# A change to a kernel

A Trainium2 kernel in Tile. Each change is traced through the code before it is run; then its result is given, and at the end why.

## The inputs

From the reference program:

~~~python
kernel_name = 'mk_conv_attn_hybrid_d2_conv_nhwc256_362c03'
~~~

The reference program's inputs, by name, type and shape:

~~~text
x: float32 [1, 64, 64, 256]
L0_conv_W1: float32 [256, 256, 1, 1]
L0_conv_W3: float32 [256, 256, 3, 3]
L0_conv_W5: float32 [256, 256, 5, 5]
L0_conv_Wdw: float32 [768, 1, 3, 3]
L0_conv_Wproj: float32 [256, 256, 1, 1]
L0_conv_temperature: float32 [8, 1, 1]
L1_attn_in_proj_w: float32 [2, 1024, 256]
L1_attn_conv_w: float32 [2, 512, 4]
L1_attn_conv_b: float32 [2, 512]
L1_attn_x_proj_w: float32 [2, 48, 512]
L1_attn_dt_proj_w: float32 [2, 512, 16]
L1_attn_dt_proj_b: float32 [2, 512]
L1_attn_A_log: float32 [2, 512, 16]
L1_attn_Dp: float32 [2, 512]
L1_attn_out_proj_w: float32 [2, 256, 512]
L1_attn_ln_g: float32 [256]
L1_attn_ln_b: float32 [256]
L1_attn_w1: float32 [512, 256]
L1_attn_b1: float32 [512]
L1_attn_w2: float32 [256, 512]
L1_attn_b2: float32 [256]
L1_ffn_Wr: float32 [256, 8]
L1_ffn_br: float32 [8]
L1_ffn_W1: float32 [8, 256, 512]
L1_ffn_b1: float32 [8, 512]
L1_ffn_W2: float32 [8, 512, 256]
L1_ffn_b2: float32 [8, 256]
L1_ffn_gamma: float32 [256]
L1_ffn_beta: float32 [256]
~~~

## The kernel

This version passes the check below. Parts that the changes do not touch are left out, as marked.

~~~python
from contextlib import ExitStack
import concourse.bass as bass
import concourse.tile as tile
from concourse import mybir
from concourse._compat import with_exitstack
from concourse.masks import make_identity
FP = mybir.dt.float32
BF = mybir.dt.bfloat16
I32 = mybir.dt.int32
U32 = mybir.dt.uint32
AF = mybir.ActivationFunctionType
ALU = mybir.AluOpType
# ... lines 13 to 15 left out
P = 128
H = W = 64
NT = H * W
C = 256
CT = C // P
N = 512
NCH = NT // N
NB = NT // P
ROWS = N // W
# ... lines 25 to 28 left out
ET = DI // P
DS = 16
# ... lines 31 to 35 left out
ORDERED = {getattr(mybir.EngineType, e) for e in ("PE", "Activation", "DVE", "Pool", "SP")}
_FIELDS = [("wdw", 54), ("temp", 2)]
# ... lines 38 to 46 left out
def step(gen, n=1):
    for _ in range(n):
        if gen is None or next(gen, StopIteration) is StopIteration:
            return False
    return True
def drain(gen):
    while step(gen):
        pass
# ... lines 55 to 74 left out
def layer_norm(cx, pool, new_psum, src, dst, mul=None, rest=0, centred=False):
    nc = cx.nc
    xc = src
    if not centred:
        ps = new_psum()
        for t in range(CT):
            nc.tensor.matmul(ps, cx.mean_mat, src[:, t, :], start=t == 0, stop=t == CT - 1)
        yield "DVE"
        xc = pool.tile([P, CT, N], FP, name="ln_xc", tag="ln_xc", bufs=1)
        nc.vector.tensor_tensor(xc, src, ps[:, None, :].to_broadcast([P, CT, N]), ALU.subtract)
    yield "ACT"
    nc.scalar.activation(dst, xc, AF.Square)
    yield "PE"
    ps = new_psum()
    for t in range(CT):
        nc.tensor.matmul(ps, cx.mean_mat, dst[:, t, :], start=t == 0, stop=t == CT - 1)
# ... lines 91 to 97 left out
    for at in range(1 + rest):
# ... lines 99 to 103 left out
    for at in range(1 + rest):
        yield "POOL" if at == rest else "DMA"
    (mul or nc.vector).tensor_tensor(dst, xc, rstd[:, None, :].to_broadcast([P, CT, N]), ALU.mult)
    yield "ACT"
def fast_norm(cx, pool, new_psum, src, dst, centred=False):
    nc = cx.nc
    xc = src
    if not centred:
        ps = new_psum()
        for t in range(CT):
            nc.tensor.matmul(ps, cx.mean_mat, src[:, t, :], start=t == 0, stop=t == CT - 1)
        xc = pool.tile([P, CT, N], FP, name="ln_xc", tag="ln_xc", bufs=1)
        nc.vector.tensor_tensor(xc, src, ps[:, None, :].to_broadcast([P, CT, N]), ALU.subtract)
    nc.scalar.activation(dst, xc, AF.Square)
    few = pool.tile([P, N // P], FP, name="ln_few", tag="ln_few", bufs=1)
    ps = new_psum()
    for j in range(N // P):
        for t in range(CT):
            nc.tensor.matmul(
                ps[:, j : j + 1], dst[:, t, P * j : P * j + P], cx.mean_mat[:, 0:1], start=t == 0, stop=t == CT - 1
            )
    nc.scalar.activation(few, ps[:, 0 : N // P], AF.Identity, bias=cx.eps)
    nc.gpsimd.tensor_tensor(few, few, cx.minus_half, ALU.pow)
    diag = pool.tile([P, N], FP, name="ln_rstd", tag="ln_rstd", bufs=1)
    for j in range(N // P):
        nc.vector.tensor_scalar(diag[:, P * j : P * j + P], cx.ident, few[:, j : j + 1], float(C), ALU.mult, ALU.mult)
# ... lines 130 to 136 stand in the diff
    TX = W // 4
    with ExitStack() as ctx:
        one = ctx.enter_context(tc.tile_pool(name="a_one", bufs=1))
        up = ctx.enter_context(tc.tile_pool(name="a_u", bufs=3))
# ... lines 141 to 146 stand in the diff
        for t in range(CT):
            for b in range(4):
                nc.sync.dma_start(
                    out=place[4 * t + b][:, 0 : 16 * W], in_=xT[P * t : P * t + P, 16 * W * b : 16 * W * (b + 1)]
                )
        xpad = one.tile([P, H + 4, CT, 4, TX + 1], FP, name="xpad")
        nc.gpsimd.memset(xpad[:, 0:2], 0.0)
        nc.gpsimd.memset(xpad[:, H + 2 : H + 4], 0.0)
        nc.gpsimd.memset(xpad[:, 2 : H + 2, :, 0:2, 0], 0.0)
        nc.gpsimd.memset(xpad[:, 2 : H + 2, :, 2:4, TX], 0.0)
        pads = [one.tile([P, HR + 10, 6, TX], FP, name=f"pad{i}") for i in range(2)]
        for pad in pads:
            nc.gpsimd.memset(pad[:, :, 0, 0], 0.0)
            nc.gpsimd.memset(pad[:, :, 5, TX - 1], 0.0)
        edges = {k: one.tile([P, 9, 6, TX], FP, name=f"edge{i}") for i, k in enumerate((0, 1, "q"))}
        out_t = one.tile([P, 4 * N], FP, name="out_t")
        wq = one.tile([P, CT, C], FP, name="wq")
        for t in range(CT):
            nc.sync.dma_start(out=wq[:, t, :], in_=w1[t, 0, :, 0, :])
        heads = one.tile([P, 4], FP, name="heads")
        nc.vector.tensor_reduce(heads, cx.ident.rearrange("p (a b) -> p a b", b=32), AX.X, ALU.add)
        wdw = one.tile([P, 54], FP, name="wdw_s")
        for kind, f in ((0, 1.0), (1, -1.0 / 6.0), (2, -2.0 / 9.0)):
            nc.vector.tensor_scalar(wdw[:, 18 * kind : 18 * kind + 18], cx.col("wdw", 18 * kind, 18), f, None, ALU.mult)
        KS = {"k": 3, "v": 5}
# ... lines 172 to 180 stand in the diff
            r = pool.tile([P, 5, C], FP, name="wr", tag=tag)
            nc.gpsimd.dma_start(out=r[:, 0:n, :], in_=RAW[kind][co, :, :, dy, :].rearrange("x p c -> p x c"))
            return r
        def weights(kind, co, dy, r):
            s = tp.tile([P, 2, C], FP, name="wx", tag="t")
            x, y = s[:, 0, :], s[:, 1, :]
            w = [r[:, i, :] for i in range(KS[kind])]
            def pair(i):
                o = tp.tile([P, 2, C], FP, name="wo", tag="t")
                return o, lambda: [
                    nc.gpsimd.dma_start(out=UD[kind][co][i + v - 1][:, dy, :], in_=o[:, v, :]) for v in range(2)
                ]
            o, store = pair(1)
            plus(x, w[0], w[2])
            if kind == "v":
# ... lines 196 to 198 left out
            plus(o[:, 1, :], x, y if kind == "v" else w[1], ALU.subtract)
            store()
            yield
            for i in (3, 5) if kind == "v" else (3,):
                o, store = pair(i)
                w_ = w if i == 3 else w[::-1]
                if kind == "k":
                    madd(x, w_[2], 4.0, w_[0])
                    odd = w_[1]
                else:
                    madd(x, w_[4], 4.0, w_[2])
                    madd(y, w_[3], 4.0, w_[1])
                    madd(x, x, 4.0, w_[0])
                    odd = y
                madd(o[:, 0, :], odd, 2.0, x)
# ... lines 214 to 220 stand in the diff
            xr = xpad[:, HR * half + o : HR * half + o + n].rearrange("p r t s e -> p (r t) s e")
            d = []
            for i in range(8 if kind == "v" else 6):
                c = i if kind == "v" else i + 1
                d.append(xr[:, :, c % 4, c // 4 : c // 4 + TX])
            def at_place(i):
                return place[i][:, 0 : n * CT * TX].rearrange("p (r j) -> p r j", j=TX)
# ... lines 228 to 233 stand in the diff
                pe, pf, pa = free[:3]
                del free[:3]
                e, f, x = at_place(pe), at_place(pf), at_place(pa)
                if a == 1 and kind == "v":
                    plus(e, d[2], d[6])
                    plus(f, d[1], d[5])
                    yield True
                    madd(e, d[4], -4.25, e)
                    madd(f, d[3], -4.25, f)
                elif a == 1:
                    madd(e, d[2], -4.0, d[4])
                    madd(f, d[1], -4.0, d[3])
                elif a == 3 and kind == "v":
                    madd(e, d[6], 4.0, d[2])
                    madd(f, d[5], 4.0, d[1])
# ... lines 249 to 251 left out
                elif a == 3:
# ... lines 253 to 264 left out
                elif a == 3:
# ... lines 266 to 270 left out
                free.append(pe)
# ... lines 272 to 274 left out
            while len(free) < 2:
                yield False
            pe, pf = free[:2]
            del free[:2]
# ... lines 279 to 300 left out
        jobs = [
# ... lines 302 to 304 left out
        at = {"load": 0, "job": 0, "used": 0}
        def feed(depth=3):
            while at["job"] < len(jobs):
                while at["load"] < min(at["job"] + 3, len(jobs)):
                    (kind, half, t), i = jobs[at["load"]]
                    if kind != "q":
                        if (kind, t) not in ready:
                            break
                        u = us[at["load"]] = up.tile([P, 5, C], FP, name="u", tag="u")
                        outer = {0: 0, PTS[kind][-1]: KS[kind] - 1}
                        nc.sync.dma_start(
                            out=u[:, 0 : KS[kind], :],
                            in_=RAW[kind][t, outer[i]] if i in outer else UD[kind][t][i - 1],
                        )
                    at["load"] += 1
                n = at["job"]
                (kind, half, t), i = jobs[n]
                if n - at["used"] >= depth or n >= at["load"] or (kind != "q" and (kind, half, i) not in V):
                    return
                ps = ms[n] = pcv.tile([P, N], FP, name="cv", tag="cv")
                if kind == "q":
                    r, s = 2 + HR * half + 16 * (i // 2), 2 - 2 * (i % 2)
                    for ci in range(CT):
                        nc.tensor.matmul(
                            ps.rearrange("p (h s j) -> p h s j", s=2, j=TX), wq[:, t, P * ci : P * ci + P],
                            xpad[:, r : r + 16, ci, s : s + 2, i % 2 : i % 2 + TX], start=ci == 0, stop=ci == CT - 1,
                        )
                else:
                    k, u, v = KS[kind], us.pop(n), V[kind, half, i]
                    for dy in range(k):
                        for ci in range(CT):
                            nc.tensor.matmul(
# ... lines 337 to 342 stand in the diff
            while at["used"] not in ms:
                assert step_fill()
# ... lines 345 to 350 stand in the diff
            return ms.pop(n)
        def rows4(x):
            return x.rearrange("p (r j) -> p r j", j=TX)
        def transform_out(kind, pad, r0):
            p, q, r, m = [rows4(out_t[:, N * i : N * i + N]) for i in range(4)]
            y = [pad[:, r0 : r0 + HR, 1 + i, :] for i in range(4)]
            def pair(a, b):
                one_, two = product(), product()
                c = tp.tile([P, N], FP, name="c", tag="t")
                nc.scalar.copy(c, two)
                plus(a, rows4(one_), rows4(c))
                plus(b, rows4(one_), rows4(c), ALU.subtract)
            f = ((-0.25, -0.5, -1.0, -2.0),) if kind == "k" else (
                (-1 / 80, -1 / 40, -1 / 20, -1 / 10), (-1 / 10, -1 / 20, -1 / 40, -1 / 80)
            )
            pair(p, q)
            yield
            for n, fs in enumerate(f):
                pair(r, m)
                madd(y[1], m, fs[1], y[1] if n else q)
                madd(y[2], r, fs[2], y[2] if n else p)
                madd(q, m, fs[3], q)
                madd(p, r, fs[0], p)
                yield
            lo, hi = (-1.5, -6.0) if kind == "k" else (4.5, -4.5)
            madd(y[0], rows4(product()), lo, p)
            madd(y[3], rows4(product()), hi, q)
            sides(pad, r0)
            yield
        def sides(pad, r0):
            nc.scalar.copy(pad[:, r0 : r0 + HR, 0, 1:TX], pad[:, r0 : r0 + HR, 4, 0 : TX - 1])
            nc.scalar.copy(pad[:, r0 : r0 + HR, 5, 0 : TX - 1], pad[:, r0 : r0 + HR, 1, 1:TX])
        def depthwise(kind, half, t, pad):
            row0, n = (LAG, H - LAG) if half else (0, LAG)
            ch = {"q": 0, "k": CT, "v": 2 * CT}[kind] + t
            dst = accp.tile([P, (H - LAG) * W], FP, name="acc", tag="acc")
            def piece(b, tap):
                dy, dx = divmod(tap, 3)
                m = n // 2
                return (
                    dst[:, m * W * b : m * W * (b + 1)].rearrange("p (h w) -> p h w", w=W),
                    pad[:, m * b + dy : m * b + dy + m, dx : dx + 4, :].rearrange("p h s j -> p h (s j)"),
                    wdw[:, 9 * ch + tap : 9 * ch + tap + 1],
                )
            for b in range(2):
                o, src, w_ap = piece(b, 0)
                nc.scalar.activation(o, src, AF.Copy, scale=w_ap)
# ... lines 398 to 403 stand in the diff
                    turn(dst, t, row0 * W // P, n * W // P // 2 * b, n * W // P // 2)
# ... lines 405 to 410 stand in the diff
            chunks = rows_left[:3]
            del rows_left[:3]
            busy[:] = chunks
            if not chunks:
                return
            ps = pms.tile([P, N], FP, name="ps", tag="ps0")
            for j, (a, _, _, _) in enumerate(chunks):
                sq = tp.tile([P, N], FP, name="sq", tag="t")
                nc.scalar.activation(sq, a, AF.Square)
                for i in range(N // P):
                    nc.tensor.matmul(
                        ps[:, 16 * j + 4 * i : 16 * j + 4 * i + 4], sq[:, P * i : P * i + P], heads,
                        start=True, stop=True,
                    )
            later(lambda: norm_inverse(chunks, ps))
        def norm_inverse(chunks, ps):
            n = 16 * len(chunks)
            rn = rp.tile([P, 48], FP, name="rn", tag="rn")
            nc.vector.tensor_scalar(rn[:, 0:n], ps[:, 0:n], 1e-24, None, ALU.max)
            nc.scalar.activation(rn[:, 0:n], rn[:, 0:n], AF.Sqrt)
            nc.vector.reciprocal(rn[:, 0:n], rn[:, 0:n])
            back = []
            for j in range(len(chunks)):
                x = tp.tile([P, 16, 32], FP, name="rx", tag="t")
                nc.scalar.copy(x, rn[:, 16 * j : 16 * j + 16, None].to_broadcast([P, 16, 32]))
                x = x.rearrange("p (i h) c -> p i (h c)", h=4)
                back.append(pms.tile([P, N], FP, name="ps", tag=f"ps{j}"))
                for i in range(N // P):
                    nc.tensor.matmul(back[j][:, P * i : P * i + P], x[:, i, :], cx.ident, start=True, stop=True)
            later(lambda: norm_apply(chunks, back))
        def norm_apply(chunks, back):
            for (a, kind, t, c), ps in zip(chunks, back):
                if kind == "q":
                    nc.vector.scalar_tensor_tensor(a, ps, temp[:, t : t + 1], a, ALU.mult, ALU.mult)
                    s = tp.tile([P, N], FP, name="qo", tag="t")
                    nc.scalar.copy(
                        s.rearrange("p (h j r) -> p h r j", j=TX, r=4), a.rearrange("p (h r j) -> p h r j", r=4, j=TX)
                    )
                    a = s
                else:
                    plus(a, a, ps, ALU.mult)
                nc.gpsimd.dma_start(out=(qd if kind == "q" else kd)[t][:, N * c : N * c + N], in_=a)
            norm_sums()
        def turn(acc, t, at0, b0, n):
            for g in range(b0, b0 + n, 4):
                m = min(4, b0 + n - g)
                ps = pms.tile([P, 4, P], FP, name="tr", tag="tr")
                for i in range(m):
                    nc.tensor.transpose(ps[:, i, :], acc[:, P * (g + i) : P * (g + i + 1)], cx.ident)
                s = tp.tile([P, 4, P], FP, name="vs", tag="t")
                nc.scalar.copy(s[:, 0:m, :], ps[:, 0:m, :])
                nc.gpsimd.dma_start(out=vd[t][:, at0 + g : at0 + g + m, :], in_=s[:, 0:m, :])
        rows_left, busy, events, clock = [], [], [], [0]
        def later(f, lag=1):
            events.append((clock[0] + lag, f))
        def tick():
            clock[0] += 1
            due = [f for n, f in events if n <= clock[0]]
            events[:] = [(n, f) for n, f in events if n > clock[0]]
            for f in due:
                f()
        with tc.manual_schedule(engines=ORDERED):
            raw = [load_raw("k", 0, dy, accp, "acc") for dy in range(2)] + [load_raw("k", 0, 2)]
# ... lines 474 to 484 left out
            ps = pms.tile([P, N], FP, name="ps", tag="ps0")
# ... lines 486 to 492 left out
            ps = pms.tile([P, N], FP, name="ps", tag="ps1")
# ... lines 494 to 498 left out
            def normalise(b):
                for t in range(CT):
                    x = place[4 * t + b][:, 0 : 16 * W].rearrange("p (h j r) -> p h r j", j=TX, r=4)
                    for s in range(2):
                        out = xpad[:, 2 + 16 * b : 18 + 16 * b, t, 2 - 2 * s : 4 - 2 * s, s : s + TX]
# ... lines 504 to 508 left out
                        else:
                            nc.scalar.activation(
                                out, x_s, AF.Identity, scale=grstd[:, t : t + 1], bias=gbias[:, t : t + 1]
# ... lines 512 to 517 left out
            for _ in range(2):
                step(first)
            normalise(3)
            def all_weights(pieces):
                r = load_raw(*pieces[0])
                for n, p in enumerate(pieces):
                    yield from (True for _ in weights(*p, r))
# ... lines 525 to 528 left out
            fills = [
                first, all_weights([("k", 1, dy) for dy in range(3)]), inputs("k", 1),
                all_weights([("v", 0, dy) for dy in range(5)]), inputs("v", 0),
                all_weights([("v", 1, dy) for dy in range(5)]), inputs("v", 1),
            ]
            pure = fills[1::2]
            def step_fill():
                held = False
                for f in list(fills):
                    if held and f not in pure:
                        continue
                    r = next(f, None)
                    if r:
                        return True
                    if r is None:
                        fills.remove(f)
# ... lines 545 to 556 stand in the diff
                    nc.gpsimd.memset(pad[:, 0, :, :], 0.0)
                if kind == "q":
                    def evacuate():
                        for i in range(4):
                            r = r0 + 16 * (i // 2)
                            nc.scalar.copy(
                                pad[:, r : r + 16, 1 + 2 * (i % 2) : 3 + 2 * (i % 2), :],
                                product().rearrange("p (h s j) -> p h s j", s=2, j=TX),
                            )
                        sides(pad, r0)
                        yield
                    main, groups = evacuate(), 1
                else:
                    main, groups = transform_out(kind, pad, r0), len(PTS[kind]) // 2
                for g in range(groups):
                    step(main)
                    feed()
# ... lines 574 to 587 stand in the diff
class Early:
    def __init__(self, cx, pool, w_in, w_x, w_dt):
        nc = self.nc = cx.nc
        self.cx, self.pool = cx, pool
        self.win = pool.tile([P, CT, 2 * DI], FP, name="win0")
        nc.sync.dma_start(out=self.win, in_=w_in[0])
        self.wx = pool.tile([P, ET, DR + 2 * DS], FP, name="wx0")
        nc.sync.dma_start(out=self.wx, in_=w_x[0])
        self.wdt = pool.tile([32 + DR, DI], FP, name="wdt")
        for d in range(2):
            nc.sync.dma_start(out=self.wdt[32 * d : 32 * d + DR, :], in_=w_dt[d])
        self.taps = pool.tile([P, ET * 4, P], FP, name="taps0")
        diagonals(cx, self.taps, 0)
    def new_u(self):
        return self.pool.tile([P, CT, N], FP, name="u", tag="u")
# ... lines 603 to 605 left out
        nc, cx = self.nc, self.cx
# ... lines 607 to 643 left out
def attention_phase(cx, early, xT, wproj, qd, kd, vd, x1d, ud):
    nc, tc = cx.nc, cx.tc
    with ExitStack() as ctx:
# ... lines 647 to 661 left out
        def load_kv(t):
            for b in range(0, NB, 8):
                nc.sync.dma_start(out=kS[:, t, P * b : P * b + 8 * P], in_=kd[t][:, P * b : P * b + 8 * P])
                nc.sync.dma_start(out=vT[:, b : b + 8, P * t : P * t + P], in_=vd[t][:, b : b + 8, :])
        def pair():
            return psc.tile([P, 2, N], FP, name="sc", tag="sc")
        def load_q(c):
            q_t = qp.tile([P, CT, N], FP, name="q", tag="q")
            for t in range(CT):
                nc.sync.dma_start(out=q_t[:, t, :], in_=qd[t][:, N * c : N * c + N])
            return q_t
        def project(c, oT):
            xr = tl.tile([P, CT, N], FP, name="xr", tag="xr")
            nc.sync.dma_start(out=xr, in_=xT[:, N * c : N * c + N].rearrange("(t p) n -> p t n", p=P))
# ... lines 676 to 694 left out
        def add(xs, ys, out=None):
            out = out or [sp.tile([P, 2, N], FP, name="s", tag="s") for _ in xs]
            for x, y, z in zip(xs, ys, out):
# ... lines 698 to 709 left out
        def sum_up(g, kb, ss):
# ... lines 711 to 717 left out
            if kb == NB - 1:
# ... lines 719 to 722 left out
                else:
                    turning.append(turn(g, rs))
        def turn(g, rs):
# ... lines 726 to 734 left out
            back = cx.rows.tile([4, N], FP, name="den_back", tag="den_back", bufs=2)
            nc.sync.dma_start(out=back.rearrange("h (p j) -> (h p) j", j=4 * N // P), in_=few)
            nc.sync.dma_start(out=rs, in_=back[:, None, :].to_broadcast([4, 32, N]))
            yield
            divide(g, rs)
        def divide(g, rs):
            nc.vector.tensor_tensor(g.oT[:, g.t, :], g.o, rs, ALU.mult)
            if g.t == CT - 1 and not g.last:
                queue.append(project(g.c, g.oT))
# ... lines 744 to 747 left out
        for c in range(NCH):
# ... lines 749 to 752 left out
            for t in range(CT):
                g, sums = Group(c, t, oT), None
                for kb in range(NB):
# ... lines 756 to 763 left out
                    for i in range(2):
                        e = ep.tile([P, 2, N], FP, name="e", tag="e")
                        nc.scalar.activation(e, ps[i], AF.Exp)
                        es.append(e)
                    if last is not None:
# ... lines 769 to 771 left out
                    if due is not None and kb % 8 == 5:
# ... lines 773 to 776 left out
                    elif kb % 8:
# ... lines 778 to 781 left out
                    if turning and kb in (7, 9, 11, 18) and not step(turning[0]):
                        turning.pop(0)
                    if (c, t, kb) == (NCH - 2, 1, 12):
                        queue.append(early.stage(ud, pair))
                    if kb % 2 and kb > 4 and queue and not step(queue[0]):
                        queue.pop(0)
# ... lines 788 to 791 left out
def general_attention_phase(cx, xT, wproj, over, qs, qd, kd, vd, md, x1d, ud):
    nc, tc = cx.nc, cx.tc
    with tc.tile_pool(name="g_q", bufs=2) as pool:
        for t in range(CT):
# ... lines 796 to 798 left out
            nc.sync.dma_start(out=qd[t], in_=q_t)
    with ExitStack() as ctx:
# ... lines 801 to 812 left out
        for t in range(CT):
            nc.sync.dma_start(out=vT[:, :, P * t : P * t + P], in_=vd[t])
# ... lines 815 to 829 left out
        def load_pair(p):
            i = p % 2
            for h in range(2):
                nc.sync.dma_start(out=kz[i][64 * h : 64 * h + 32, :], in_=kd[p // 2][rows(p, h), :])
# ... lines 834 to 836 left out
        def maxima(p):
# ... lines 838 to 841 left out
            def load_q(c):
                for h in range(2):
                    nc.gpsimd.dma_start(
                        out=qb[c % 3][64 * h : 64 * h + 32, h, :], in_=qd[p // 2][rows(p, h), N * c : N * c + N]
                    )
            load_q(0)
            for b in range(NB):
# ... lines 849 to 851 left out
                for kc in range(NCH):
                    ps = pmx.tile([P, 2, N], FP, name="mx", tag="mx")
                    for h in range(2):
                        nc.tensor.matmul(
                            ps[:, h, :], qb[(b // 4) % 3][:, h, P * (b % 4) : P * (b % 4) + P],
                            kb16[:, N * kc : N * kc + N], start=True, stop=True,
                        )
                    nc.vector.tensor_reduce(part[:, :, kc : kc + 1], ps, AX.X, ALU.max)
                    if kc == NCH - 1:
# ... lines 861 to 868 left out
        def project(c):
            xr = tl.tile([P, CT, N], FP, name="xr", tag="xr")
            nc.sync.dma_start(out=xr, in_=xT[:, N * c : N * c + N].rearrange("(t p) n -> p t n", p=P))
# ... lines 872 to 888 left out
        def load_qx(p, c):
            q_t = qx[c % 3]
            for h in range(2):
                nc.sync.dma_start(
                    out=q_t[64 * h : 64 * h + 32, h, :], in_=qd[p // 2][rows(p, h), N * c : N * c + N]
# ... lines 894 to 900 left out
        for p in range(4):
# ... lines 902 to 905 left out
            for c in range(NCH):
# ... lines 907 to 917 left out
                for kb in range(NB):
# ... lines 919 to 925 left out
                    if last is not None:
                        weigh(*last)
                    last = (kb, e)
                    step(behind)
# ... lines 930 to 941 left out
def mamba_phase(cx, early, w_in, w_x, w_out, w1, w2, x1d, ud, bcd, dtd, x2d, u2d, usum):
    nc, tc = cx.nc, cx.tc
    with ExitStack() as ctx:
# ... lines 945 to 954 left out
        py = ctx.enter_context(tc.tile_pool(name="c_py", bufs=1, space=PSUM))
# ... lines 956 to 964 left out
        for d in range(2):
            for lst, have, src, shape, nm in (
                (win, early.win, w_in, [P, CT, 2 * DI], "win"), (wx, early.wx, w_x, [P, ET, DR + 2 * DS], "wx"),
                (wout, None, w_out, [P, ET, C], "wout"),
            ):
                if d == 0 and have is not None:
                    lst.append(have)
                    continue
                t_ = one.tile(shape, FP, name=f"{nm}{d}")
                nc.sync.dma_start(out=t_, in_=src[d])
                lst.append(t_)
            aneg.append(one.tile([P, ET * DS], FP, name=f"aneg{d}"))
            halo.append(halos[:, d])
            st = one.tile([P, DI // 32, SQ], FP, name=f"state{d}")
            nc.vector.memset(st, 0.0)
            state.append(st)
            if d == 0:
                taps.append(early.taps)
                continue
            tp = one.tile([P, ET * 4, P], FP, name=f"taps{d}")
            diagonals(cx, tp, d)
            taps.append(tp)
        wdt = early.wdt
        w1s = one.tile([P, CT, 2 * C], FP, name="w1s")
        nc.sync.dma_start(out=w1s, in_=w1)
# ... lines 990 to 1012 left out
        def load_u(i):
            c, d = divmod(i, 2)
# ... lines 1015 to 1021 left out
        def prepare(q):
# ... lines 1023 to 1034 left out
            for _ in range(4):
# ... lines 1036 to 1072 left out
            nc.scalar.activation(ex, ex, AF.Exp, scale=-1.0)
            yield
            rds, sums = {}, {}
            for e in range(ET + 2):
                if e < ET:
                    rd = rds[e] = few()
                    nc.scalar.activation(rd, ex[:, e, :], AF.Identity, scale=-1.0, bias=-1.0)
                    nc.scalar.add(rd, rd, 1.0)
                if e > 1:
                    nc.scalar.copy(dt[:, e - 2, :], sums.pop(e - 2))
                if 0 < e <= ET:
                    ps = sums[e - 1] = mm_psum()
                    for v, x in enumerate((rds.pop(e - 1), ex[:, e - 1, :], dt[:, e - 1, :])):
# ... lines 1086 to 1090 left out
            for at, (v, e) in enumerate(((0, 0), (1, 0), (0, 1), (1, 1), (0, 2), (0, 3))):
# ... lines 1092 to 1096 left out
                if at in (1, 3):
                    z = sp.tile([P, 2, N], FP, name="z", tag="z", bufs=3)
                    got.setdefault("z", []).append(z)
# ... lines 1100 to 1104 left out
        def dt_piece(q, v, e, ex=None, eng=nc.gpsimd):
# ... lines 1106 to 1116 left out
            else:
# ... lines 1118 to 1120 left out
                for w, piece in enumerate((dt[:, e, :], x)):
                    nc.sync.dma_start(out=dtd[2 * q + w][e].rearrange("p j n -> (p j) n"), in_=piece)
        def load_first(q, h):
            t_ = got_first[q, h] = ip.tile([P, 4, 2], FP, name="first_r", tag="first_r", bufs=1)
            rows = first_rows.pop((q, h)).rearrange("(c j) e -> c (j e)", j=4)
            nc.sync.dma_start(out=t_.rearrange("p j e -> p (j e)"), in_=rows[:, None].to_broadcast([32, 4, 8]))
        def carry(q, h, part):
            tiles = slice(2 * h, 2 * h + 2)
            if part == 0:
                x = brought[q, h] = ip.tile([P, 2, 2, SQ], FP, name="brought", tag="in")
                first = got_first.pop((q, h)).rearrange("p (a b) e -> p e a b", b=2)[:, :, :, 1]
                a = aneg[q % 2].rearrange("p (e a b k) -> p e a b k", e=ET, a=2, b=2)[:, tiles, :, 1, :]
                nc.gpsimd.tensor_tensor(x, a, first[..., None].to_broadcast([P, 2, 2, SQ]), ALU.mult)
            elif part == 1:
# ... lines 1135 to 1138 left out
        def load_bc(i, k):
            tiles = []
            for nm, r in (("b", 0), ("c", DS)):
# ... lines 1142 to 1144 left out
                tiles.append(t_)
            bcs[i, k] = tiles
        def load_dt(i, e, j):
            tiles = []
            for v, nm in enumerate(("dtr", "dtxr")):
# ... lines 1150 to 1154 left out
                tiles.append(t_)
            dts[i, e, j] = tiles
        def output(i):
            c, d = divmod(i, 2)
# ... lines 1159 to 1173 left out
        def tail(c):
# ... lines 1175 to 1179 left out
            for t in range(CT):
                nc.scalar.activation(
                    hn[:, t, :], hn[:, t, :], AF.Identity, scale=cx.col("lng", t), bias=cx.col("lnb", t)
# ... lines 1183 to 1186 left out
            yield "PE"
# ... lines 1188 to 1190 left out
            for f in range(FT):
# ... lines 1192 to 1196 left out
                nc.scalar.activation(a, ps, AF.Identity, scale=0.01, bias=b1c[:, f : f + 1])
                yield "PE"
                nc.vector.scalar_tensor_tensor(a, ps, cx.col("b1", f), a, ALU.add, ALU.max)
            x2 = m
            for co in range(CT):
# ... lines 1202 to 1207 left out
                yield "PE"
# ... lines 1209 to 1217 left out
        def start():
# ... lines 1219 to 1239 left out
            def soft(e):
# ... lines 1241 to 1244 left out
                nc.scalar.activation(ex[:, e, :], ex[:, e, :], AF.Exp, scale=-1.0)
# ... lines 1246 to 1250 left out
            def log(e):
# ... lines 1252 to 1254 left out
            log(0)
# ... lines 1256 to 1260 left out
            step(norm)
            step(norm)
            soft(1)
            step(norm)
# ... lines 1265 to 1267 left out
            step(norm)
# ... lines 1269 to 1273 left out
            step(norm)
            load_bc(0, 2)
            zs = in_pair(0, ET)
            for e in range(1, ET):
                log(e)
            inflow(1)
            step(norm)
            load_bc(0, 3)
            yield
            for h in range(2):
                z = sp.tile([P, 2, N], FP, name="z", tag="z", bufs=3)
                got.setdefault("z", []).append(z)
# ... lines 1286 to 1292 left out
            step(norm)
# ... lines 1294 to 1307 left out
        def last_output():
            g, m = gots[2 * NCH - 1]["xc"], m_of[NCH - 1]
            ps = [mm_psum() for _ in range(CT)]
# ... lines 1311 to 1319 left out
        def last_tail(c):
# ... lines 1321 to 1326 left out
            nc.scalar.activation(hn[:, 0, :], hn[:, 0, :], AF.Identity, scale=cx.col("lng", 0), bias=cx.col("lnb", 0))
            nc.vector.tensor_scalar(hn[:, 1, :], hn[:, 1, :], cx.col("lng", 1), cx.col("lnb", 1), ALU.mult, ALU.add)
            ps = [mm_psum() for _ in range(CT)]
            for h in range(2):
                a = tl.tile([P, 2, N], FP, name="a1a", tag=("ln_xc", "a1b")[h])
                pv = pda.tile([P, 2, N], FP, name="pv", tag="da")
                for v in range(2):
# ... lines 1334 to 1338 left out
                    nc.scalar.activation(a[:, v, :], pv[:, v, :], AF.Identity, scale=0.01, bias=b1c[:, f : f + 1])
                    nc.vector.scalar_tensor_tensor(a[:, v, :], pv[:, v, :], cx.col("b1", f), a[:, v, :], ALU.add, ALU.max)
                halves.append(a)
# ... lines 1342 to 1354 left out
        slots = [
            (i, e, k, j) for i in range(2 * NCH) for e in range(ET) for k in range(SQ) for j in (0, 2)
        ]
# ... lines 1358 to 1360 left out
        def decay(n):
# ... lines 1362 to 1365 left out
            for v in range(2):
                a = SQ * (4 * e + j + v) + k
                nc.scalar.activation(
                    da[:, v, :], dts[i, e, j][0][:, v, :], AF.Exp, scale=aneg[i % 2][:, a : a + 1]
# ... lines 1370 to 1378 left out
        def recur(n):
            i, e, k, j = slots[n]
            da, u = das[n].rearrange("p v n -> p (v n)"), us.pop(n).rearrange("p v n -> p (v n)")
# ... lines 1382 to 1397 left out
        def keep(n):
            i, e, k, j = slots[n]
            g = 4 * e + j
            nc.scalar.copy(state[i % 2][:, g : g + 2, k], das.pop(n)[:, :, N - 1])
        def sum_states(n):
            i, e, k, _ = slots[n]
# ... lines 1404 to 1412 left out
        def close(i, e):
            g, z = gots[i]["xc"], gots[i]["z"]
            nc.vector.tensor_tensor(g[:, e, :], ys.pop((i, e)), z[e // 2][:, e % 2, :], ALU.mult)
# ... lines 1416 to 1419 left out
        FULL = {
            "PE": {0, 1, 2, 3, 4, 5, 6, 7, 9, 18, 19, 20, 21, 24, 26, 29, 30},
            "ACT": {0, 6, 7, 8, 16, 17, 18, 19, 20, 21, 22, 23, 30, 31},
            "POOL": {0, 1, 2, 4, 24, 25, 26, 27, 28, 29, 30, 31},
            "DVE": {8, 16},
            "DMA": {},
        }
        needs = ["PE"]
        with tc.manual_schedule(engines=ORDERED):
            gots[0] = {"u": early.u}
            begin = start()
            step(begin)
            coming = prepare(1)
            tails, prep, out, ending = [], None, None, None
            for n, (i, e, k, j) in enumerate(slots):
# ... lines 1435 to 1462 left out
                if 1 <= at <= 3 and out is not None:
                    step(out)
                    if at == 3:
                        out = None
                        if (i - 1) % 2:
                            tails.append(tail((i - 1) // 2))
# ... lines 1469 to 1471 left out
                if i == 0:
                    step(begin)
                step(prep, LATE.get(at, 1) if i == 0 else 1)
                if at >= SPS - AHEAD and i + 2 < 2 * NCH:
                    coming = coming or prepare(i + 2)
                    step(coming)
# ... lines 1478 to 1481 left out
                elif at in (10, 30) and 1 < i + (at > 16) < 2 * NCH:
                    carry(i + (at > 16), at < 16, 1)
                if i == 2 * NCH - 1 and at in (26, 28):
                    ending = ending or last_output()
                    step(ending)
                if tails and (i == 2 * NCH - 1 or at not in FULL[needs[0]]):
                    needs[0] = next(tails[0], None)
                    if needs[0] is None:
                        tails.pop(0)
                        needs[0] = "PE"
# ... lines 1492 to 1497 left out
def expert_phase(cx, experts, x2d, u2d, usum, outT):
    nc, tc = cx.nc, cx.tc
    with ExitStack() as ctx:
# ... lines 1501 to 1511 left out
        ps = pln.tile([P, N], FP, name="ln", tag="ln")
# ... lines 1513 to 1560 left out
        for k in range(2):
# ... lines 1562 to 1580 left out
            w1s.append(ew[:, 0:a].rearrange("p (t f) -> p t f", t=CT))
            w2s.append(w2k)
            b1s.append(ew[:, b:c])
        ps = pln.tile([P, N], FP, name="ln", tag="ln")
# ... lines 1585 to 1608 left out
        for c in range(NCH):
            u, x = load(c)
            h = hp.tile([P, 2, FT, N], FP, name="h", tag="h")
            for k in range(2):
                for f in range(FT):
# ... lines 1614 to 1619 left out
                    step(behind)
# ... lines 1621 to 1636 left out
def kernel_body(
    ctx: ExitStack, tc: tile.TileContext, xT, small, gmat, w1, w3, w5, wproj,
    w_in, w_x, w_dt, w_out, w_m1, w_m2, experts, outT,
):
    const = ctx.enter_context(tc.tile_pool(name="const", bufs=1))
    dram = ctx.enter_context(tc.tile_pool(name="dram", bufs=1, space=DRAM))
    nc = tc.nc
    cx = Ctx(tc, const, dram, small)
    cx.gmat_in = gmat
    usum = const.tile([P, CT, NCH], FP, name="usum")
    def scratch(n, shape, nm):
        return [dram.tile(shape, FP, name=f"{nm}{i}") for i in range(n)]
    qd = scratch(CT, [P, NT], "qd")
    kd = scratch(CT, [P, NT], "kd")
    qg = scratch(CT, [P, NT], "qg")
    md = scratch(4, [64, P], "md")
    x1d = scratch(NCH, [P, CT, N], "x1d")
    ud = scratch(NCH, [P, CT, N], "ud")
    bcd, dtd = scratch(2 * NCH, [2 * DS, N], "bcd"), scratch(4 * NCH, [ET, 32, 4, N], "dtd")
# ... lines 1656 to 1661 stand in the diff
        scratch(NCH, [P, CT, N], "x1g"), scratch(NCH, [P, CT, N], "ug"), scratch(NCH, [P, CT, N], "x2g"),
        scratch(NCH, [P, CT, N], "u2g"), scratch(2 * NCH, [2 * DS, N], "bcg"),
        scratch(4 * NCH, [ET, 32, 4, N], "dtg"),
    )
    temp = const.tile([P, CT], FP, name="temp")
    nc.vector.tensor_scalar(temp, cx.col("temp", 0, CT), SAFE, -SAFE, ALU.min, ALU.max)
    over = const.tile([P, CT], FP, name="over")
    nc.vector.tensor_scalar(over, cx.col("temp", 0, CT), -1.0, None, ALU.mult)
    nc.vector.tensor_tensor(over, over, cx.col("temp", 0, CT), ALU.max)
    nc.vector.tensor_scalar(over, over, 1.0 / SAFE, 1.0, ALU.mult, ALU.max)
    hot = const.tile([P, NE], FP, name="hot")
    nc.vector.tensor_scalar(hot, cx.col("heads", 0, NE), -1.0, None, ALU.mult)
    nc.vector.tensor_tensor(hot, hot, cx.col("heads", 0, NE), ALU.max)
    hottest = const.tile([P, 1], FP, name="hottest")
# ... lines 1676 to 1682 stand in the diff
        mamba_phase(cx, early, w_in, w_x, w_out, w_m1, w_m2, x1d, ud, bcd, dtd, x2d, u2d, usum)
    expert_phase(cx, experts, x2d, u2d, usum, outT)
    with tc.If(nc.values_load(beyond[0:1, 0:1]) > 0):
        general_attention_phase(cx, xT, wproj, over, qd, qg, kd, vd, md, x1g, ug)
        with tc.tile_pool(name="early", bufs=1) as pool:
            early = Early(cx, pool, w_in, w_x, w_dt)
            with tc.tile_pool(name="g_psx", bufs=2, space=PSUM) as psx:
                drain(early.stage(ug, lambda: psx.tile([P, 2, N], FP, name="sx", tag="sx")))
            mamba_phase(cx, early, w_in, w_x, w_out, w_m1, w_m2, x1g, ug, bcg, dtg, x2g, u2g, usum)
        expert_phase(cx, experts, x2g, u2g, usum, outT)
def _layout(i):
    import numpy as np
    def chan(a):
        a = a.reshape(-1, P, *a.shape[1:])
        return np.moveaxis(a, 0, 1).reshape(P, -1)
    def quads(a):
        return a.reshape(DI // 32, 32, SQ, 4).transpose(1, 3, 0, 2).reshape(P, -1)
    def weave(a):
        return np.moveaxis(a.reshape(ET, 4, 32, *a.shape[1:]), 1, 2).reshape(a.shape)
    def lhs(w):
        return np.moveaxis(w.T.reshape(-1, P, w.shape[0]), 0, 1)
    def conv_w(w):
        k = w.shape[-1]
        return w.reshape(CT, P, CT, P, k, k).transpose(0, 5, 3, 4, 2, 1).reshape(CT, k, P, k, C)
    quad = np.arange(DS).reshape(SQ, 4).T.reshape(-1)
# ... lines 1708 to 1711 left out
    fields = {
        "wdw": chan(i["L0_conv_Wdw"].reshape(3 * C, 9)),
        "temp": chan(np.repeat(i["L0_conv_temperature"].reshape(-1), 32)),
# ... lines 1715 to 1725 left out
    small = np.concatenate([fields[n] for n, _ in _FIELDS], axis=1)
# ... lines 1727 to 1735 left out
    return {
        "xT": i["x"].reshape(NT, C).T,
        "small": small,
        "gmat": np.kron(np.eye(P // 8), np.ones((8, 8)) / 8).astype(np.float32),
        "w1": conv_w(i["L0_conv_W1"]), "w3": conv_w(i["L0_conv_W3"]), "w5": conv_w(i["L0_conv_W5"]),
        "wproj": lhs(i["L0_conv_Wproj"].reshape(C, C)),
        "w_in": np.stack([lhs(np.concatenate([weave(w[:DI]), w[DI:]])) for w in i[a + "in_proj_w"]]),
        "w_x": np.stack([lhs(weave(w[order].T).T) for w, order in zip(i[a + "x_proj_w"], orders)]),
        "w_dt": np.stack([weave(w).T for w in i[a + "dt_proj_w"]]),
        "w_out": np.stack([lhs(w) for w in i[a + "out_proj_w"]]),
        "w_m1": lhs(i[a + "w1"]), "w_m2": lhs(i[a + "w2"]),
        "experts": experts,
    }
def kernel(**inputs):
# ... lines 1750 to 1754 left out
    for name, value in _layout(inputs).items():
        value = np.ascontiguousarray(value)
        arrays[f"in_{name}"] = value
        args[name] = nc.dram_tensor(f"in_{name}", value.shape, mybir.dt.from_np(value.dtype), kind="ExternalInput").ap()
# ... lines 1759 to 1762 left out
    return np.ascontiguousarray(r.results[0]["outT"].T).reshape(1, H, W, C)
~~~

## The check

Each version is built for the chip and then run in the instruction-level simulator with its race detector on. The run must end, and the outputs must be finite and agree with the reference within bounds. A version can fail by a data race, a semaphore race, a deadlock, NaN or inf, wrong values, a read of memory that it has not written, or a refusal by the build. The simulator fills memory that was never written with NaN and refuses most reads of bytes that still belong to an earlier tile. Tile gives a tile its slot at its first write; tiles of one tag take their slots in the order in which the code first writes them, while other ready work may be reordered; a deadlock over slots is found when the kernel is built.

## Change 1, to the kernel above

~~~diff
--- before.py
+++ after.py
@@ -130,7 +130,7 @@
     ps = new_psum()
     nc.tensor.matmul(ps, cx.mean_mat, diag, start=True, stop=True)
     nc.vector.tensor_tensor(dst, xc, ps[:, None, :].to_broadcast([P, CT, N]), ALU.mult)
-def conv_phase(cx, xT, w1, w3, w5, temp, qd, kd, vd, uk, uv):
+def conv_phase(cx, xT, w1, w3, w5, temp, qd, kd, vd, uk, uv, kc):
     nc, tc = cx.nc, cx.tc
     HR = 32
     LAG = 24
@@ -141,6 +141,7 @@
         rp = ctx.enter_context(tc.tile_pool(name="a_r", bufs=1))
         tp = ctx.enter_context(tc.tile_pool(name="a_t", bufs=6))
         accp = ctx.enter_context(tc.tile_pool(name="a_acc", bufs=3))
+        kp = ctx.enter_context(tc.tile_pool(name="a_kp", bufs=2))
         pcv = ctx.enter_context(tc.tile_pool(name="a_pcv", bufs=4, space=PSUM))
         pms = ctx.enter_context(tc.tile_pool(name="a_pms", bufs=1, space=PSUM))
         place = [one.tile([P, 36 * CT * TX], FP, name=f"v{i}") for i in range(9)]
@@ -172,9 +173,18 @@
         PTS = {"k": (1, 2, 3, 4, 0, 5), "v": (1, 2, 3, 4, 5, 6, 0, 7)}
         RAW = {"k": w3, "v": w5}
         UD = {"k": uk, "v": uv}
+        T = {"PE": 0.0, "DVE": 0.0}
+        COST = {"k": 5.2, "v": 8.6, "q": 1.8}
+        def spent(out):
+            n = 1
+            for m in out.shape[1:]:
+                n *= m
+            T["DVE"] += 0.146 + 0.00105 * n
         def madd(out, x, f, y):
+            spent(out)
             nc.vector.scalar_tensor_tensor(out, x, f, y, ALU.mult, ALU.add)
         def plus(out, x, y, op=ALU.add):
+            spent(out)
             nc.vector.tensor_tensor(out, x, y, op)
         def load_raw(kind, co, dy, pool=rp, tag="wr"):
             n = KS[kind]
@@ -214,7 +224,7 @@
                 madd(o[:, 1, :], odd, -2.0, x)
                 store()
                 yield
-        V, free = {}, list(range(9))
+        V, free, since, done = {}, list(range(9)), {}, {}
         def inputs(kind, half):
             n = HR + KS[kind] - 1
             o = 3 - KS[kind] // 2 - 1
@@ -228,6 +238,7 @@
             def stand(i, s):
                 V[kind, half, i] = place[s].rearrange("p (r t j) -> p r t j", t=CT, j=TX)
                 where[kind, half, i] = s
+                since[kind, half, i] = T["DVE"]
             for a in range(1, 7 if kind == "v" else 5, 2):
                 while len(free) < 3:
                     yield False
@@ -337,6 +348,7 @@
                                 rows4(ps), u[:, dy, P * ci : P * ci + P], v[:, dy : dy + HR, ci, :],
                                 start=dy + ci == 0, stop=dy == k - 1 and ci == CT - 1,
                             )
+                done[n] = T["PE"] = max(T["PE"], since.get((kind, half, i), 0.0)) + COST[kind]
                 at["job"] += 1
         def product():
             feed()
@@ -345,6 +357,7 @@
                 feed()
             n = at["used"]
             at["used"] += 1
+            T["DVE"] = max(T["DVE"], done[n])
             (kind, half, t), i = jobs[n]
             if kind != "q" and t == CT - 1:
                 free.append(where.pop((kind, half, i)))
@@ -398,6 +411,7 @@
             for b in range(2):
                 for tap in range(1, 9):
                     o, src, w_ap = piece(b, tap)
+                    spent(o)
                     nc.vector.scalar_tensor_tensor(o, src, w_ap, o, ALU.mult, ALU.add)
                     yield
                 if kind == "v":
@@ -405,6 +419,41 @@
             if kind != "v":
                 c0 = row0 // ROWS
                 rows_left.extend((dst[:, N * j : N * j + N], kind, t, c0 + j) for j in range(n // ROWS))
+                if not busy:
+                    norm_sums()
+        def depthwise_k(t):
+            KB = 16
+            def fetch(b):
+                x = kp.tile([P, KB + 2, 6, TX], FP, name="kr", tag="kr")
+                lo, hi = max(KB * b - 1, 0), min(KB * b + KB + 1, H)
+                at0 = lo - (KB * b - 1)
+                if at0:
+                    nc.gpsimd.memset(x[:, 0], 0.0)
+                if hi - lo + at0 < KB + 2:
+                    nc.gpsimd.memset(x[:, KB + 1], 0.0)
+                nc.gpsimd.dma_start(out=x[:, at0 : at0 + hi - lo], in_=kc[t][:, lo:hi])
+                return x
+            x, dst = fetch(0), None
+            yield
+            for b in range(H // KB):
+                if b % 2 == 0:
+                    dst = accp.tile([P, (H - LAG) * W], FP, name="acc", tag="acc")
+                y = fetch(b + 1) if b + 1 < H // KB else None
+                o = dst[:, KB * W * (b % 2) : KB * W * (b % 2 + 1)]
+                for tap in range(9):
+                    dy, dx = divmod(tap, 3)
+                    src = x[:, dy : dy + KB, dx : dx + 4, :].rearrange("p h s j -> p h (s j)")
+                    w_ap = wdw[:, 9 * (CT + t) + tap : 9 * (CT + t) + tap + 1]
+                    o3 = o.rearrange("p (h w) -> p h w", w=W)
+                    if tap == 0:
+                        nc.scalar.activation(o3, src, AF.Copy, scale=w_ap)
+                    else:
+                        spent(o)
+                        nc.vector.scalar_tensor_tensor(o3, src, w_ap, o3, ALU.mult, ALU.add)
+                        yield
+                x = y
+                for j in range(KB // ROWS):
+                    rows_left.append((o[:, N * j : N * j + N], "k", t, KB // ROWS * b + j))
                 if not busy:
                     norm_sums()
         def norm_sums():
@@ -545,12 +594,27 @@
                     else:
                         held = True
                 return False
-            share = {"k": 5, "q": 4, "v": 3}
+            put_off = []
+            def step_put_off():
+                while put_off:
+                    if step(put_off[0]):
+                        return True
+                    put_off.pop(0)
+                return False
+            def ahead(lag):
+                while True:
+                    n = min(at["used"] + 1, len(jobs) - 1)
+                    end = done.get(n, T["PE"])
+                    if T["DVE"] + lag >= end or not (step_fill() or step_put_off()):
+                        return
+                    feed()
             before = None
             for n, (kind, half, t) in enumerate(units):
-                pad, r0 = pads[n % 2], 9 if half else 1
+                pad, r0 = pads[n % 2], 9 if half and kind != "k" else 1
                 edge = edges["q" if kind == "q" else t]
-                if half:
+                if kind == "k":
+                    pass
+                elif half:
                     nc.scalar.copy(pad[:, 0:9], edge)
                     nc.gpsimd.memset(pad[:, HR + 9, :, :], 0.0)
                 else:
@@ -574,14 +638,24 @@
                     tick()
                     for _ in range(-(-18 // groups)):
                         step(before)
-                    for _ in range(share[kind]):
-                        step_fill()
+                    ahead(0.5)
                     feed()
                 drain(main)
                 drain(before)
+                before = None
+                if kind == "k":
+                    nc.gpsimd.dma_start(out=kc[t][:, HR * half : HR * half + HR], in_=pad[:, 1 : HR + 1])
+                    if half:
+                        put_off.append(depthwise_k(t))
+                    continue
                 if not half:
                     nc.scalar.copy(edge, pad[:, LAG : LAG + 9])
                 before = depthwise(kind, half, t, pad)
+            while put_off:
+                step(before)
+                step(before)
+                step_put_off()
+                tick()
             drain(before)
             while events:
                 tick()
@@ -1656,6 +1730,7 @@
     x2d = scratch(NCH, [P, CT, N], "x2d")
     u2d = scratch(NCH, [P, CT, N], "u2d")
     vd = scratch(CT, [P, NB, P], "vd")
+    kc = scratch(CT, [P, 64, 6, 16], "kc")
     uk = [scratch(4, [P, 3, C], f"uk{co}") for co in range(CT)]
     uv = [scratch(6, [P, 5, C], f"uv{co}") for co in range(CT)]
     x1g, ug, x2g, u2g, bcg, dtg = (
@@ -1676,7 +1751,7 @@
     nc.vector.tensor_reduce(hottest, hot, AX.X, ALU.max)
     beyond = const.tile([P, 1], I32, name="beyond")
     nc.vector.tensor_scalar(beyond, hottest, SAFE, None, ALU.is_gt)
-    conv_phase(cx, xT, w1, w3, w5, temp, qd, kd, vd, uk, uv)
+    conv_phase(cx, xT, w1, w3, w5, temp, qd, kd, vd, uk, uv, kc)
     with tc.tile_pool(name="early", bufs=1) as pool:
         early = Early(cx, pool, w_in, w_x, w_dt)
         attention_phase(cx, early, xT, wproj, qd, kd, vd, x1d, ud)
~~~

### Trace

1. Hunks in order.
- `conv_phase` gains parameter `kc`.
- New pool `a_kp`, bufs 2, in SBUF.
- `T`, `COST` and `spent` are host-side numbers; `madd` and `plus` call `spent`.
- `since` and `done` are dictionaries, filled in `stand` and `feed`; `product` reads `done[n]`.
- `depthwise` calls `spent(o)`.
- New `depthwise_k(t)` uses tags `kr` and `acc`, DRAM `kc[t]`, columns of `wdw`, and `rows_left`.
- `share` is replaced by `put_off`, `step_put_off` and `ahead`.
- k units always take `r0 = 1`, skip the edge copies and memsets, and store `pad[:, 1:33]` to `kc`.
- A closing loop runs `put_off`.
- `kc` is allocated as two `[P, 64, 6, 16]` DRAM tiles and passed in.

2. SBUF space in bytes per partition.
- Nine places of 36*2*16*4 = 4608 give 41472; xpad 68*2*4*17*4 = 36992; two pads of 16128 give 32256; three edges of 3456 give 10368.
- out_t 8192; wq 2048; heads and wdw about 250; u 15360; wr and rn 5312; six t tiles 12288; three acc tiles 30720.
- Together about 195260. The new `kr` tile is 18*6*16*4 = 6912, and two are 13824, giving about 209080.
- The Trainium skill puts usable SBUF at about 208 KiB (SBUF page), which is 212992. About 3.9 KB remain for the constants and the small tiles of the left-out lines. The identity and `mean_mat` take 1024. The width of `small` and the tiles of lines 474 to 512 are not printed, so the sum cannot be finished. A refusal is possible but not shown.

3. Does the host model read a missing key? `done[n]` is set in `feed` right after the matmuls of job n, when `ms[n]` also exists. `product` loops until `at["used"]` is in `ms`, then reads `done[n]`. `since.get(..., 0.0)` covers q. `ahead` uses `done.get(n, T["PE"])`. No KeyError. `spent` needs `out.shape[1:]`, present on every AP passed. `T` is defined before `madd` is first called.

4. Can `ahead` spin for ever? Each pass either advances a fill or put-off generator, or returns. Both sets are finite: `step_put_off` pops an exhausted generator and `step_fill` removes one. It ends.

5. Are all bytes of the `kc` store written? The store takes pad rows 1 to 32, all 6 columns, 16 places.
- Columns 1 to 4 come from `y[i] = pad[:, 1:33, 1+i]` in `transform_out`.
- `sides` writes column 0 places 1 to 15 and column 5 places 0 to 14.
- Column 0 place 0 and column 5 place 15 are zeroed by the initial memsets over all rows, and no edge copy disturbs their zeros.
- All written. The source is `[P, 32, 6, 16]`, as is `kc[t][:, 32*half : 32*half+32]`.

6. `fetch` by hand, KB = 16.
- b=0: lo 0, hi 17, at0 = 1; row 0 is zeroed, rows 1 to 17 are loaded, 18 in all.
- b=1: lo 15, hi 33, at0 = 0; 18 rows.
- b=3: lo 47, hi 64; 17 rows, and row 17 is zeroed.
- Tap dy reads rows dy to dy+15, so image row r uses r-1 to r+1. Padding is right at both ends.
- `kc` is a Tile DRAM tile, and the generator is appended only after the half 1 store, so both writes are traced before any read. Halo rows 31 and 32 cross the halves; both are stored by then.

7. Output indices: `o` is 1024 columns at 0 or 1024 of a 2560-column acc. KB // ROWS = 2 chunks, at 2b + j: 0,1 then 2,3, up to 6,7. Those eight cover `kd[t]`. Weight column 9*(CT+t)+tap equals the old ch = CT + t. Tap 0 overwrites and the others accumulate, so nothing unwritten is read.

8. `kr` slots. At b=1, `fetch(2)` needs one of two slots; block 0's taps have all been emitted and `x` is block 1. At b=2 and 3 the same holds. The second t starts only once the first generator has finished. No slot is held by a later reader. The last `fetch` is skipped by `b + 1 < H // KB`.

9. Remaining units. For q and v halves, `r0` and the edge handling are as before; `edges[t]` is now used by v only, written at half 0 and read at half 1. After a k unit `before = None`, and `step(None)` returns False by its first test. `pads[n % 2]` of a k unit is reused two units later; its store is a traced reader.

10. Could the `acc` tag, bufs 3, run out on ordered queues? A q or k acc tile stays held until its chunks pass `norm_apply`, emitted only by ticks. `ahead` can emit put-off steps with no tick between them.
- In a v group two products cost 17.2 µs of the PE estimate. In the two middle groups the transform spends roughly 4 µs and five steps of `before` about 5 to 7.5. Spare time is therefore about 5 µs or more, and one put-off step costs 0.146 + 0.00105*1024 = 1.22: about four steps per group or more, fewer when fills run first.
- One K acc takes 16 steps, several groups and several ticks. Its four chunks need two batches of two ticks each. With one v acc beside it, K0 can be gone before a third K tile is asked for.

11. The tighter case is a q backlog. A q unit has one group, so one tick, and all 18 steps of `before` come in it. If four q units come in a row, A0 has 3 chunks and is applied two ticks after its sums. In the unit after the last q, an earlier acc can still wait for its apply while the next is also held and the current one is being written: three held. A put-off step past `fetch(0)` in that same group would ask for a fourth, and its ACT write would precede the apply that frees one: a deadlock.

12. Does that happen? It needs a put-off generator pending, fills out of work, and the DVE estimate behind. Inside q units with a `before` the taps cost 15 to 24 µs against 7.2 µs of PE, so `T["DVE"]` can run ahead and `ahead` return at once. Where it does, the estimate must be overtaken in the first v group, while v weights and inputs are tried first by `step_fill() or step_put_off()`. The order of `units` is in lines 298 to 300, left out. The fault is possible, not shown.

13. Closing loop: each pass takes two steps of `before`, one put-off step and one tick, so 16 ticks pass per K acc while four ticks clear its chunks. Then `while events` flushes the rest, and `norm_sums` restarts from `norm_apply` until `rows_left` is empty. All chunks are stored.

14. Tag `t` and PSUM. `depthwise_k` allocates `t` only through `norm_sums`, guarded by `not busy`; `busy` stays set until the next `norm_sums`, so `ps0` to `ps2` have one batch at a time. An open weights tile holds one or two of six slots, and the others cycle.

15. Weighing: values, coverage, halo and key order close. Two open risks remain: the acc supply in step 11, a deadlock, and the tight space in step 2, a refusal. Neither is reached on the printed lines. The riskiest new access is the `kc` read across the halves, closed by `if half: put_off.append(depthwise_k(t))` after the store. The forecast is a pass, with moderate doubt.

Verdict before the run: it passes the check (chance of passing: 62 in 100).

### Result

The version deadlocked.

~~~text
DeadlockException: Deadlock detected!
Tile acc_1860 (needed by I-1864, InstActivation from kernel.py::449) is waiting for a slot of tag 'acc' (without tag= or offset=, a tile's tag is its name) of pool 'a_acc' (bufs=3); all of that tag's slots are held by acc_1264, acc_1477, acc_1783.
Tile cv_1885 (needed by I-1886, InstMatmult from kernel.py::339) is waiting for a slot of tag 'cv' (without tag= or offset=, a tile's tag is its name) of pool 'a_pcv' (bufs=4); all of that tag's slots are held by cv_1745, cv_1801, cv_1820, cv_1866.
Tile u_1989 (needed by I-1990, InstDMACopy from kernel.py::326) is waiting for a slot of tag 'u' (without tag= or offset=, a tile's tag is its name) of pool 'a_u' (bufs=3); all of that tag's slots are held by u_1931, u_1939, u_1975.
If the tiles on a line above must be live at the same time, raise bufs= for their tag or give some of them another tag.
  line 1835, in kernel: with tile.TileContext(nc) as tc:
~~~

## Trying a fix

Step 11 found this: `acc_1860`, first written by I-1864 (line 449, `depthwise_k`'s tap 0), is its fourth tile; `acc_1264`, `acc_1477` and `acc_1783` are held. The `cv` and `u` waits likely follow. Both `acc` requests must emit owed `norm_apply` calls first, which `depthwise` needs equally.

~~~diff
--- before.py
+++ after.py
@@ -394,8 +394,14 @@
             nc.scalar.copy(pad[:, r0 : r0 + HR, 0, 1:TX], pad[:, r0 : r0 + HR, 4, 0 : TX - 1])
             nc.scalar.copy(pad[:, r0 : r0 + HR, 5, 0 : TX - 1], pad[:, r0 : r0 + HR, 1, 1:TX])
+        def new_acc():
+            while len({
+                (kind, t, c // 4 if kind == "k" else c >= LAG // ROWS) for _, kind, t, c in rows_left + busy
+            }) > 1:
+                tick()
+            return accp.tile([P, (H - LAG) * W], FP, name="acc", tag="acc")
         def depthwise(kind, half, t, pad):
             row0, n = (LAG, H - LAG) if half else (0, LAG)
             ch = {"q": 0, "k": CT, "v": 2 * CT}[kind] + t
-            dst = accp.tile([P, (H - LAG) * W], FP, name="acc", tag="acc")
+            dst = new_acc()
             def piece(b, tap):
                 dy, dx = divmod(tap, 3)
@@ -438,5 +444,5 @@
             for b in range(H // KB):
                 if b % 2 == 0:
-                    dst = accp.tile([P, (H - LAG) * W], FP, name="acc", tag="acc")
+                    dst = new_acc()
                 y = fetch(b + 1) if b + 1 < H // KB else None
                 o = dst[:, KB * W * (b % 2) : KB * W * (b % 2 + 1)]
~~~

At each request at most one tile is owed to `norm_apply` and one belongs to the other open generator, so the new one is the third of three. Pending chunks keep `busy` filled and an event queued, so the loop ends. Extra ticks use `t` and PSUM tiles whose last uses are already traced. No space is added. A hidden fault in `kc` or in left-out lines remains possible, but a pass is likely. Chance of passing: 85 in 100.

The patched version passed the check.

The run confirms that the deadlock is gone; the patched version was not run on a chip. The patch cures the fault and gives up `norm_apply`'s delay where it ticks early. That can be sooner than needed, since an open K tile's chunks count as owed. The two guarded requests were not tested apart. "Both `acc` requests" overlooks `load_raw("k", 0, dy, accp, "acc")`, which stays unguarded.

## Why change 1 failed

The rule, from the code and the message: with ordered queues, no use that releases a slot may stand, directly or through what it waits for, behind the first write that waits for that slot. A `norm_apply` written after tap 0 of `depthwise_k` has its DVE work behind tap 1, which waits for tap 0 on ACT. Before the change no put-off generator took `acc` tiles: `depthwise` made one per unit, and each group of a unit brought a `tick()`. Which q, k or v tiles the three holders are is not shown, so the run does not confirm the q backlog that step 11 describes.

On a chip. The build stops while the instructions are being ordered, so no program exists and nothing reaches a chip.

The trace in hindsight. Step 12 left the mechanism of step 11 as "possible, not shown", and step 15 forecast a pass on the ground that "Neither is reached on the printed lines"; that forecast was wrong.

Step 10 had offered comfort from an average of about four put-off steps per group. That average is no bound. The printed condition `T["DVE"] + lag >= end or not (step_fill() or step_put_off())` limits only estimated time, and the loop body calls `feed()` but never `tick()`. A missing guard on a shared three-slot tag should have outweighed a rough timing estimate.

The space risk of step 2 is not what the message reports, and the patched version, which changes no pool and no tile shape, was built.

To carry over. When deferred work that allocates from a shared tag is driven by a time estimate on ordered queues, check that the code itself keeps each slot's last use from waiting, directly or through other queues, behind the first write that needs the slot, for instance by writing that use earlier; an average pace is no guard.
